# A change to a kernel

A Trainium2 kernel in Tile. Each change is traced through the code before it is run; then its result is given, and at the end why.

## The kernel

This version passes the check below.

~~~python
from contextlib import ExitStack
import concourse.bass as bass
import concourse.tile as tile
from concourse import mybir
from concourse.bass import ds
from concourse.masks import make_identity
from concourse._compat import with_exitstack
F32 = mybir.dt.float32
I32 = mybir.dt.int32
AF = mybir.ActivationFunctionType
ALU = mybir.AluOpType
AX = mybir.AxisListType
PSUM = bass.MemoryType.PSUM
P = 128
H = 16
DH = 16
HB = 32
A = 64
NEG = -1e30
LN_EPS = 1e-05
PERIOD = 16
ROW_MASK = (16, 0)
ROW_MAX = (17, 1)
@with_exitstack
def cond_resid_kernel(
    ctx: ExitStack,
    tc: tile.TileContext,
    x: bass.AP,
    xT: bass.AP,
    fT: bass.AP,
    lens: bass.AP,
    lang: bass.AP,
    subj: bass.AP,
    ptype: bass.AP,
    wq: bass.AP,
    wk: bass.AP,
    wv: bass.AP,
    wo: bass.AP,
    bo: bass.AP,
    bcols: bass.AP,
    ad1: bass.AP,
    ad2: bass.AP,
    adn: bass.AP,
    swT: bass.AP,
    sw: bass.AP,
    sb: bass.AP,
    sbT: bass.AP,
    pw: bass.AP,
    mask_d: bass.AP,
    pool_d: bass.AP,
    tw_d: bass.AP,
    out: bass.AP,
):
    nc = tc.nc
    B, S, D = x.shape
    L = ad1.shape[0]
    NS = swT.shape[0]
    NP = B // 2
    const = ctx.enter_context(tc.tile_pool(name="const", bufs=1))
    io = ctx.enter_context(tc.tile_pool(name="io", bufs=2))
    work = ctx.enter_context(tc.tile_pool(name="work", bufs=2))
    small = ctx.enter_context(tc.tile_pool(name="small", bufs=2))
    ps_s = ctx.enter_context(tc.tile_pool(name="ps_s", bufs=1, space=PSUM))
    ps_av = ctx.enter_context(tc.tile_pool(name="ps_av", bufs=1, space=PSUM))
    ps_g = ctx.enter_context(tc.tile_pool(name="ps_g", bufs=3, space=PSUM))
    def g_tile(name):
        return ps_g.tile([P, 512], F32, tag="g", name=name)
    ctx.enter_context(tc.manual_schedule())
    len_i = const.tile([B, 1], I32, name="len_i")
    nc.sync.dma_start(out=len_i, in_=lens)
    bcols_in = const.tile([P, 12], F32, name="bcols_in")
    nc.sync.dma_start(out=bcols_in, in_=bcols)
    bqs, bks, bvs, bps, bss = (bcols_in[:, 2 * n : 2 * n + 2] for n in range(5))
    pbs, pvs = bcols_in[:, 10:11], bcols_in[:, 11:12]
    wqs = const.tile([P, 2, D], F32, name="wqs")
    wks = const.tile([P, 2, D], F32, name="wks")
    wvs = const.tile([P, 2, D], F32, name="wvs")
    wos = const.tile([P, 2, D], F32, name="wos")
    pws = const.tile([P, 2, A], F32, name="pws")
    ids = const.tile([1, 3, B], I32, name="ids")
    xconst = const.tile([P, D], F32, name="xconst")
    nc.sync.dma_start(out=wqs, in_=wq)
    nc.scalar.dma_start(out=wks, in_=wk)
    pos_i = const.tile([B, S], I32, name="pos_i")
    nc.gpsimd.iota(pos_i, pattern=[[1, S]], base=0, channel_multiplier=0)
    row_i = const.tile([P, 2], I32, name="row_i")
    nc.gpsimd.iota(row_i, pattern=[[P, 2]], base=1, channel_multiplier=1)
    one = const.tile([1, 1], F32, name="one")
    nc.vector.memset(one, 1.0)
    mhalf = const.tile([P, 4], F32, name="mhalf")
    nc.vector.memset(mhalf, -0.5)
    warm = const.tile([1, 1], F32, name="warm")
    nc.scalar.activation(warm, one, AF.Exp)
    rows = const.tile([1, 6, P], F32, name="rows")
    nc.vector.memset(rows, 0.0)
    rv = rows.rearrange("o n (j e) -> o n j e", e=HB)
    for n, (lo, hi) in enumerate(
        ((0, DH), (DH, HB))
        + tuple((r, r + 1) for r in ROW_MASK)
        + tuple((r, r + 1) for r in ROW_MAX)
    ):
        nc.vector.memset(rv[:, n, :, lo:hi], 1.0)
    cols_ps = g_tile("cols_ps")
    for n in range(6):
        nc.tensor.matmul(
            cols_ps[:, n : n + 1], lhsT=rows[:, n, :], rhs=one, start=True, stop=True
        )
    cols = const.tile([P, 6], F32, name="cols")
    nc.vector.tensor_copy(cols, cols_ps[:, 0:6])
    qscale = const.tile([P, 2], F32, name="qscale")
    nc.vector.tensor_scalar(qscale, cols[:, 0:2], 0.25, None, ALU.mult)
    pos = const.tile([B, S], F32, name="pos")
    nc.vector.tensor_copy(pos, pos_i)
    len_f = const.tile([B, 1], F32, name="len_f")
    nc.vector.tensor_copy(len_f, len_i)
    nc.vector.tensor_scalar(pos, pos, len_f, NEG, ALU.is_ge, ALU.mult)
    nc.gpsimd.dma_start(out=mask_d, in_=pos)
    v_bufs, nm_bufs = [], []
    for i in range(3):
        v_ = const.tile([P, 2, H, HB], F32, name=f"vpad{i}")
        nc.gpsimd.memset(v_, 0.0)
        nc.gpsimd.memset(v_[:, :, :, DH : DH + 1], 1.0)
        v_bufs.append(v_)
    ident = const.tile([P, P], F32, name="ident")
    make_identity(nc, ident)
    for i in range(2):
        nm_ = const.tile([P, 2, 2, P], F32, name=f"nmpad{i}")
        nc.gpsimd.memset(nm_, 0.0)
        nm_bufs.append(nm_)
    bcol = const.tile([P, 6], F32, name="bcol")
    qbias = const.tile([P, 2, 2], F32, name="qbias")
    kbias = const.tile([P, 2, 2], F32, name="kbias")
    def shifted(w, shift, name):
        b_ps = g_tile(name)
        for c in range(2):
            for ci in range(2):
                nc.tensor.matmul(
                    b_ps[:, c : c + 1],
                    lhsT=w[:, ci, c * P : (c + 1) * P],
                    rhs=shift[:, ci : ci + 1],
                    start=(ci == 0),
                    stop=(ci == 1),
                )
        return b_ps
    def spread_bias(bias, at, row):
        for u in range(2):
            nc.vector.tensor_tensor(
                bias[:, u, :],
                bcol[:, at : at + 2],
                cols[:, u : u + 1].to_broadcast([P, 2]),
                ALU.mult,
            )
            nc.vector.tensor_tensor(
                bias[:, u, :],
                bias[:, u, :],
                cols[:, row + u : row + u + 1].to_broadcast([P, 2]),
                ALU.add,
            )
    def setup_q():
        ps = shifted(wqs, bss, "bq_ps")
        nc.vector.tensor_tensor(bcol[:, 0:2], ps[:, 0:2], bqs, ALU.add)
        nc.vector.tensor_scalar(bcol[:, 0:2], bcol[:, 0:2], 0.25, None, ALU.mult)
        spread_bias(qbias, 0, 2)
    def setup_k():
        ps = shifted(wks, bps, "bk_ps")
        nc.vector.tensor_tensor(bcol[:, 2:4], ps[:, 0:2], bks, ALU.add)
        spread_bias(kbias, 2, 4)
        for t_, w in ((wvs, wv), (wos, wo), (pws, pw)):
            nc.scalar.dma_start(out=t_, in_=w)
        nc.scalar.dma_start(out=xconst, in_=bo.to_broadcast([P, D]))
    def setup_ks():
        for n, src in enumerate((lang, subj, ptype)):
            nc.sync.dma_start(out=ids[:, n, :], in_=src)
        ps = shifted(wks, bss, "bks_ps")
        nc.vector.tensor_tensor(bcol[:, 4:6], ps[:, 0:2], bks, ALU.add)
    heads = const.tile([P, 8], F32, name="heads")
    vbc = const.tile([P, P], F32, name="vbc")
    bvw = const.tile([P, 2, P], F32, name="bvw")
    def setup_rest():
        nc.vector.memset(heads, 0.0)
        for j in range(4):
            r = slice(j * HB, (j + 1) * HB)
            for u in range(2):
                nc.vector.tensor_copy(
                    heads[r, 4 * u + j : 4 * u + j + 1], cols[r, u : u + 1]
                )
        nc.vector.tensor_copy(bvw, bvs.unsqueeze(2).to_broadcast([P, 2, P]))
        nc.vector.tensor_copy(vbc, pvs.to_broadcast([P, P]))
        xc_ps = g_tile("xc_ps")
        for c in range(2):
            nc.tensor.matmul(
                xc_ps[:, 0:D], lhsT=bvw[:, c, :], rhs=wos[:, c, :],
                start=(c == 0), stop=(c == 1),
            )
        nc.vector.tensor_tensor(xconst, xc_ps[:, 0:D], xconst, ALU.add)
    def setup_pool():
        rcnt3 = const.tile([P, 3, 2], F32, name="rcnt3")
        nc.vector.tensor_copy(rcnt3[:, 0, :], row_i)
        nc.vector.tensor_scalar(
            rcnt3[:, 1, :], rcnt3[:, 0, :], -1.0, float(S + 1), ALU.mult, ALU.add
        )
        nc.vector.memset(rcnt3[:, 2, :], float(S - 1))
        rc3 = const.tile([P, 3, 2], F32, name="rc3")
        nc.vector.reciprocal(rc3, rcnt3)
        for n, (op, sign) in enumerate(
            ((ALU.is_ge, -1), (ALU.is_ge, 1), (ALU.not_equal, 1))
        ):
            m_ = work.tile([P, 2, S + 1], F32, tag="mk", name=f"mk{n}")
            nc.gpsimd.memset(m_[:, :, 0:S], 0.0)
            for q in range(2):
                nc.gpsimd.affine_select(
                    out=m_[:, q, 0:S],
                    in_=m_[:, q, 0:S],
                    compare_op=op,
                    fill=NEG,
                    base=-sign * q * P,
                    pattern=[[sign, S]],
                    channel_multiplier=-sign,
                )
            nc.gpsimd.tensor_copy(m_[:, :, S : S + 1], rc3[:, n, :].unsqueeze(2))
            nc.gpsimd.dma_start(
                out=pool_d[n].rearrange("p (q s) -> p q s", q=2), in_=m_
            )
    setup = {-7: setup_q, -4: setup_k, -3: setup_ks, 2: setup_rest, 4: setup_pool}
    T = {}
    def transposed(b, src, name, copy):
        ps = g_tile(f"{name}_ps{b}").rearrange("p (c s) -> p c s", c=2)
        for cc in range(2):
            for q in range(2):
                nc.tensor.transpose(
                    ps[:, cc, q * P : (q + 1) * P],
                    src[:, q, cc * P : (cc + 1) * P],
                    ident,
                )
        t_ = work.tile([P, 2, S], F32, tag="T", name=f"{name}{b}", bufs=4)
        copy(t_, ps)
        return t_
    def product(b, lhsT, rhs, name):
        n = rhs.shape[2]
        ps = g_tile(f"{name}{b}").rearrange("p (q n) -> p q n", q=2)
        for q in range(2):
            for c in range(2):
                nc.tensor.matmul(
                    ps[:, q, :n], lhsT=lhsT(c, q), rhs=rhs[:, c, :],
                    start=(c == 0), stop=(c == 1),
                )
        return ps
    def bc_q(row):
        return row.unsqueeze(1).to_broadcast([P, 2, row.shape[1]])
    def setup_tw_bias():
        sbTs = const.tile([P, 2, NS], F32, name="sbTs")
        nc.sync.dma_start(out=sbTs, in_=sbT)
        ps = g_tile("tb_ps")
        for c in range(2):
            for i in range(2):
                nc.tensor.matmul(
                    ps[i * A : (i + 1) * A, 0:NS],
                    lhsT=pws[:, c, :],
                    rhs=sbTs[:, c, :],
                    start=(c == 0),
                    stop=(c == 1),
                )
        tb = const.tile([P, NS], F32, name="tb")
        nc.vector.tensor_tensor(tb, ps[:, 0:NS], pbs.to_broadcast([P, NS]), ALU.add)
        T["tb"] = tb
    def setup_tw_load(s):
        sw_ = io.tile([P, 2, D], F32, tag="sw", name=f"sw{s}", bufs=2)
        nc.sync.dma_start(out=sw_, in_=sw[s])
        T["sw", s] = sw_
    def setup_tw(s):
        sw_ = T.pop(("sw", s))
        ps = g_tile(f"tw_ps{s}")
        for ci in range(2):
            for co in range(2):
                nc.tensor.matmul(
                    ps[:, ci * A : (ci + 1) * A],
                    lhsT=sw_[:, co, ci * P : (ci + 1) * P],
                    rhs=pws[:, co, :],
                    start=(co == 0),
                    stop=(co == 1),
                )
        tw = io.tile([P, 2 * A + 1], F32, tag="tws", name=f"tws{s}", bufs=1)
        nc.vector.tensor_tensor(
            tw[:, 0 : 2 * A], ps[:, 0 : 2 * A], pws.rearrange("p c n -> p (c n)"), ALU.add
        )
        nc.vector.tensor_copy(tw[:, 2 * A : 2 * A + 1], T["tb"][:, s : s + 1])
        nc.sync.dma_start(out=tw_d[s], in_=tw)
    def load_T(p):
        for name, src in (("fT", fT), ("xT", xT)):
            t_ = io.tile([P, 2, 2, S], F32, tag=name, name=f"{name}{p}", bufs=3 if name == "fT" else 2)
            queue = nc.scalar if (name, p) == ("xT", 0) else nc.sync
            queue.dma_start(out=t_, in_=src[p])
            T[name, p] = t_
    def load_x(p):
        xs = io.tile([P, 2, 2, D], F32, tag="xs", name=f"xs{p}")
        for i in range(2):
            nc.sync.dma_start(
                out=xs[:, i], in_=x[2 * p + i].rearrange("(q p) d -> p q d", p=P)
            )
        nc.gpsimd.tensor_tensor(
            xs.rearrange("p b q d -> p (b q) d"),
            xs.rearrange("p b q d -> p (b q) d"),
            xconst.unsqueeze(1).to_broadcast([P, 4, D]),
            ALU.add,
        )
        T["xbo", p] = xs
    def load_adapter(p, i):
        b = 2 * p + i
        if i == 0:
            T["a2", p] = io.tile([P, D], F32, tag="a2", name=f"a2_{p}")
        il = nc.sync.value_load(ids[0:1, 0, b : b + 1], min_val=0, max_val=L - 1)
        a1 = io.tile([P, 2 * A + 1], F32, tag="a1", name=f"a1_{b}", bufs=3)
        nc.sync.dma_start(out=a1, in_=ad1[ds(il, 1)].rearrange("o p n -> (o p) n"))
        nc.sync.dma_start(
            out=T["a2", p][i * A : (i + 1) * A, :],
            in_=ad2[ds(il, 1)].rearrange("o p n -> (o p) n"),
        )
        an = io.tile([P, 3 * D], F32, tag="an", name=f"an{b}", bufs=3)
        nc.sync.dma_start(out=an, in_=adn[ds(il, 1)].to_broadcast([P, 3 * D]))
        T["a1", b], T["an", b] = a1, an
    def load_subject(p):
        for b in (2 * p, 2 * p + 1):
            is_ = nc.sync.value_load(ids[0:1, 1, b : b + 1], min_val=0, max_val=NS - 1)
            ws = io.tile([P, 2, D], F32, tag="ws", name=f"ws{b}", bufs=3)
            nc.sync.dma_start(out=ws, in_=swT[ds(is_, 1)].rearrange("o p c n -> (o p) c n"))
            wb = io.tile([P, D], F32, tag="wb", name=f"wb{b}", bufs=3)
            nc.sync.dma_start(out=wb, in_=sb[ds(is_, 1)].to_broadcast([P, D]))
            tw = io.tile([P, 2 * A + 1], F32, tag="tw", name=f"tw{b}", bufs=3)
            nc.sync.dma_start(out=tw, in_=tw_d[ds(is_, 1)].rearrange("o p n -> (o p) n"))
            T["ws", b], T["wb", b], T["tw", b] = ws, wb, tw
    def load_pool(p):
        for b in (2 * p, 2 * p + 1):
            ip = nc.sync.value_load(ids[0:1, 2, b : b + 1], min_val=0, max_val=2)
            mk = work.tile([P, 2, S + 1], F32, tag="mk", name=f"mk_{b}")
            nc.sync.dma_start(
                out=mk,
                in_=pool_d[ds(ip, 1)].rearrange("o p (q s) -> (o p) q s", q=2),
            )
            T["mk", b] = mk
    def proj_ps(p, w, src, c, name):
        ps = g_tile(f"{name}{p}_{c}")
        for ci in range(2):
            nc.tensor.matmul(
                ps,
                lhsT=w[:, ci, c * P : (c + 1) * P],
                rhs=T[src, p][:, ci].rearrange("p b s -> p (b s)"),
                start=(ci == 0),
                stop=(ci == 1),
            )
        return ps
    def spread(ps, dst, c, scale, bias):
        for u in range(2):
            nc.scalar.activation(
                dst[:, u, c].rearrange("p b s -> p (b s)"),
                ps,
                AF.Identity,
                bias=bias[:, u, c : c + 1],
                scale=scale[:, u : u + 1],
            )
    def proj_q(p, c):
        if c == 0:
            T["q", p] = work.tile([P, 2, 2, 2, S], F32, tag="q", name=f"q{p}")
            T["qc", p] = work.tile([P, 2, 2, S], F32, tag="qc", name=f"qc{p}", bufs=1)
        ps = proj_ps(p, wqs, "fT", c, "qps")
        spread(ps, T["q", p], c, qscale, qbias)
        nc.vector.tensor_scalar(
            T["qc", p][:, c].rearrange("p b s -> p (b s)"),
            ps, 0.25, bcol[:, c : c + 1], ALU.mult, ALU.add,
        )
    def proj_k(p, c):
        if c == 0:
            T["k", p] = work.tile([P, 2, 2, 2, S], F32, tag="k", name=f"k{p}")
        ps = proj_ps(p, wks, "xT", c, "kps")
        spread(ps, T["k", p], c, cols, kbias)
        if c == 1:
            for u in range(2):
                nc.sync.dma_start(
                    out=T["k", p][ROW_MASK[u] : P : HB, u].rearrange(
                        "p c b s -> p c (b s)"
                    ),
                    in_=mask_d[2 * p : 2 * p + 2, :]
                    .rearrange("b s -> (b s)")
                    .unsqueeze(0)
                    .unsqueeze(0)
                    .to_broadcast([4, 2, 2 * S]),
                )
    def proj_ks(p, c):
        if c == 0:
            T["prod", p] = work.tile([P, 2, 2, S], F32, tag="prod", name=f"prod{p}", bufs=1)
        ps = proj_ps(p, wks, "fT", c, "ksps")
        nc.vector.scalar_tensor_tensor(
            T["prod", p][:, c].rearrange("p b s -> p (b s)"),
            ps,
            bcol[:, 4 + c : 5 + c],
            T["qc", p][:, c].rearrange("p b s -> p (b s)"),
            ALU.add,
            ALU.mult,
        )
    def own(p, i):
        b = 2 * p + i
        ps = g_tile(f"own_ps{b}")[:, 0:32].rearrange("p (q h) -> p q h", q=2)
        for q in range(2):
            for c in range(2):
                nc.tensor.matmul(
                    ps[:, q, c * 8 : (c + 1) * 8],
                    lhsT=T["prod", p][:, c, i, q * P : (q + 1) * P],
                    rhs=heads,
                    start=True,
                    stop=True,
                )
        t_ = small.tile([P, 2, H], F32, tag="own", name=f"own{b}")
        nc.vector.tensor_copy(t_, ps)
        T["own", b] = t_
    def proj_v(p, i):
        b = 2 * p + i
        ps = product(
            b, lambda c, q: T["xT", p][:, c, i, q * P : (q + 1) * P], wvs, "v_ps"
        )
        vp = v_bufs[b % 3]
        nc.scalar.copy(
            vp[:, :, :, 0:DH], ps.rearrange("p q (h e) -> p q h e", e=DH)
        )
    def s1(p, i, n):
        b, (c, u) = 2 * p + i, divmod(n, 2)
        if n == 0:
            T["nmx", b] = small.tile([P, 2, 2, 2, 4], F32, tag="nmx", name=f"nmx{b}")
        ps = ps_s.tile([P, 2048], F32, tag="s", name=f"s1_{b}_{n}").rearrange(
            "p (j q s) -> p j q s", j=4, q=2
        )
        for q in range(2):
            for j in range(4):
                r = slice(j * HB, (j + 1) * HB)
                nc.tensor.matmul(
                    ps[:, j, q, :],
                    lhsT=T["q", p][r, u, c, i, q * P : (q + 1) * P],
                    rhs=T["k", p][r, u, c, i, :],
                    start=True,
                    stop=True,
                )
        nc.vector.tensor_reduce(
            T["nmx", b][:, :, c, u, :].rearrange("p q j -> p j q"),
            ps,
            AX.X,
            ALU.max,
            negate=True,
        )
    def maxima(p, i):
        b = 2 * p + i
        nm = nm_bufs[b % 2]
        nmv = nm[:, :, :, 0:8]
        ow = T["own", b].rearrange("p q (c e) -> p q c e", c=2)
        nmx = T["nmx", b].rearrange("p q c u j -> p q c (u j)")
        for q in range(2):
            nc.vector.scalar_tensor_tensor(
                nmv[:, q], ow[:, q], -1.0, nmx[:, q], ALU.mult, ALU.min
            )
        nc.vector.tensor_tensor(ow, ow, nmv, ALU.add)
        eown = small.tile([P, 2, H], F32, tag="eown", name=f"eown{b}")
        nc.scalar.activation(eown, T["own", b], AF.Exp)
        T["eown", b] = eown
    def max_rows(p, i):
        b = 2 * p + i
        nm = nm_bufs[b % 2]
        ps = g_tile(f"nm_ps{b}").rearrange("p (c s) -> p c s", c=2)
        for c in range(2):
            for q in range(2):
                nc.tensor.transpose(ps[:, c, q * P : (q + 1) * P], nm[:, q, c, :], ident)
        t_ = small.tile([8, 2, S], F32, tag="nmT", name=f"nmT{b}")
        nc.scalar.copy(t_, ps[0:8])
        for u in range(2):
            nc.sync.dma_start(
                out=T["q", p][ROW_MAX[u] : P : HB, u, :, i, :], in_=t_[4 * u : 4 * u + 4]
            )
    def self_values(p, i):
        b = 2 * p + i
        ps = product(
            b, lambda c, q: T["fT", p][:, c, i, q * P : (q + 1) * P], wvs, "vs_ps"
        )
        vse = work.tile([P, 2, H, DH], F32, tag="vse", name=f"vse{b}")
        nc.vector.tensor_tensor(
            vse,
            ps.rearrange("p q (h e) -> p q h e", e=DH),
            T["eown", b].unsqueeze(3).to_broadcast([P, 2, H, DH]),
            ALU.mult,
        )
        T["vse", b] = vse
    def s2(p, i, n):
        b, (c, u) = 2 * p + i, divmod(n, 2)
        ps = ps_s.tile([P, 2048], F32, tag="s", name=f"s2_{b}_{n}").rearrange(
            "p (j k s) -> p j k s", j=4, k=2
        )
        for k in range(2):
            for j in range(4):
                r = slice(j * HB, (j + 1) * HB)
                nc.tensor.matmul(
                    ps[:, j, k, :],
                    lhsT=T["k", p][r, u, c, i, k * P : (k + 1) * P],
                    rhs=T["q", p][r, u, c, i, :],
                    start=True,
                    stop=True,
                )
        e = work.tile([P, 4, 2, S], F32, tag="e", name=f"e{b}_{n}")
        nc.scalar.activation(e, ps, AF.Exp)
        T["e", b, n] = e
    def av(p, i, n):
        b, (c, u) = 2 * p + i, divmod(n, 2)
        if u == 0:
            T["av", b] = ps_av.tile([P, 2, S], F32, tag="av", name=f"av{b}_{c}")
        ps, e = T["av", b], T.pop(("e", b, n))
        for k in range(2):
            for j in range(4):
                nc.tensor.matmul(
                    ps[j * HB : (j + 1) * HB, u, :],
                    lhsT=v_bufs[b % 3][:, k, c * 8 + u * 4 + j, :],
                    rhs=e[:, j, k, :],
                    start=(k == 0),
                    stop=(k == 1),
                )
        if u == 1:
            t_ = work.tile([P, 2, S], F32, tag="avT", name=f"avT{b}_{c}")
            nc.scalar.copy(t_, ps)
            T["avT", b, c] = t_
    def av_back(p, i, c):
        b = 2 * p + i
        ps = g_tile(f"av2_ps{b}_{c}").rearrange("p (q n) -> p q n", q=2)
        t_ = T.pop(("avT", b, c))
        for q in range(2):
            for u in range(2):
                nc.tensor.transpose(
                    ps[:, q, u * P : (u + 1) * P], t_[:, u, q * P : (q + 1) * P], ident
                )
        pv_ = ps.rearrange("p q (h e) -> p q h e", e=HB)
        if c == 0:
            T["z", b] = small.tile([P, 2, H], F32, tag="zs", name=f"zs{b}")
        h = slice(c * 8, (c + 1) * 8)
        vse, z = T["vse", b], T["z", b]
        nc.vector.tensor_tensor(vse[:, :, h], pv_[:, :, :, 0:DH], vse[:, :, h], ALU.add)
        nc.vector.tensor_tensor(
            z[:, :, h], pv_[:, :, :, DH], T["eown", b][:, :, h], ALU.add
        )
        if c == 1:
            nc.vector.reciprocal(z, z)
            att = work.tile([P, 2, D], F32, tag="att", name=f"att{b}", bufs=1)
            nc.vector.tensor_tensor(
                att.rearrange("p q (h e) -> p q h e", e=DH),
                vse,
                z.unsqueeze(3).to_broadcast([P, 2, H, DH]),
                ALU.mult,
            )
            T["att", b] = att
    def att_T(p, i):
        b = 2 * p + i
        T["attT", b] = transposed(b, T.pop(("att", b)), "attT", nc.scalar.copy)
    def out_proj(p, i):
        b = 2 * p + i
        t_, an = T.pop(("attT", b)), T["an", b]
        ps = product(b, lambda c, q: t_[:, c, q * P : (q + 1) * P], wos, "o_ps")
        x1 = work.tile([P, 2, D], F32, tag="x1", name=f"x1_{b}", bufs=3)
        nc.vector.tensor_tensor(x1, ps, T["xbo", p][:, i], ALU.add)
        x1c = work.tile([P, 2, D], F32, tag="y", name=f"x1c{b}", bufs=3)
        nc.gpsimd.tensor_tensor(x1c, x1, bc_q(an[:, 2 * D : 3 * D]), ALU.add)
        T["x1", b], T["y", b] = x1, x1c
    def x1_T(p, i):
        b = 2 * p + i
        x1 = T.pop(("x1", b))
        T["x1T", b] = transposed(b, x1, "x1T", nc.scalar.copy)
        x1b = work.tile([P, 2, D], F32, tag="x2", name=f"x1b{b}", bufs=3)
        nc.gpsimd.tensor_tensor(x1b, x1, bc_q(T["an", b][:, D : 2 * D]), ALU.add)
        T["x2", b] = x1b
    def hidden(p):
        ps = g_tile(f"h_ps{p}")[:, 0:S]
        for c in range(2):
            for i in range(2):
                b = 2 * p + i
                nc.tensor.matmul(
                    ps[i * A : (i + 1) * A, :],
                    lhsT=T["a1", b][:, c * A : (c + 1) * A],
                    rhs=T["x1T", b][:, c, :],
                    start=(c == 0),
                    stop=(c == 1),
                )
        h = work.tile([P, S], F32, tag="hT", name=f"hT{p}")
        for i in range(2):
            r = slice(i * A, (i + 1) * A)
            nc.scalar.activation(
                h[r, :], ps[r, :], AF.Relu, bias=T["a1", 2 * p + i][r, 2 * A : 2 * A + 1]
            )
        T["h", p] = h
    def adapted(p):
        pss = [
            g_tile(f"y_ps{2 * p + i}").rearrange("p (q n) -> p q n", q=2)
            for i in range(2)
        ]
        h, a2 = T.pop(("h", p)), T.pop(("a2", p))
        for q in range(2):
            for i in range(2):
                r = slice(i * A, (i + 1) * A)
                nc.tensor.matmul(
                    pss[i][:, q, :],
                    lhsT=h[r, q * P : (q + 1) * P],
                    rhs=a2[r, :],
                    start=True,
                    stop=True,
                )
        for i in range(2):
            y = T["y", 2 * p + i]
            nc.vector.tensor_tensor(y, pss[i], y, ALU.add)
    def norm_stats(p):
        mv = small.tile([P, 4, nc.vector.BN_AGGR_DIM], F32, tag="mv", name=f"mv{p}")
        for i in range(2):
            for q in range(2):
                st = small.tile(
                    [P, nc.vector.BN_STATS_DIM], F32, tag="st", name=f"st{p}_{i}_{q}"
                )
                nc.vector.bn_stats(st, T["y", 2 * p + i][:, q, :])
                nc.vector.bn_aggr(mv[:, 2 * i + q, :], st)
        rstd = small.tile([P, 4], F32, tag="rstd", name=f"rstd{p}")
        nc.gpsimd.tensor_scalar(rstd, mv[:, :, 1], LN_EPS, None, ALU.add)
        nc.gpsimd.tensor_tensor(rstd, rstd, mhalf, ALU.pow)
        T["mv", p], T["rstd", p] = mv, rstd
    def norm(p, i):
        b = 2 * p + i
        y, x2, an = T.pop(("y", b)), T["x2", b], T["an", b]
        mv, rstd = T["mv", p], T["rstd", p]
        for q in range(2):
            n = 2 * i + q
            nc.vector.scalar_tensor_tensor(
                y[:, q, :], y[:, q, :], mv[:, n, 0:1], an[:, 0:D],
                ALU.subtract, ALU.mult,
            )
            nc.vector.scalar_tensor_tensor(
                x2[:, q, :], y[:, q, :], rstd[:, n : n + 1], x2[:, q, :],
                ALU.mult, ALU.add,
            )
    def x2_T(p, i):
        b = 2 * p + i
        x2 = T.pop(("x2", b))
        T["x2T", b] = transposed(b, x2, "x2T", nc.scalar.copy)
        x2b = work.tile([P, 2, D], F32, tag="x3", name=f"x2b{b}", bufs=4)
        nc.gpsimd.tensor_tensor(x2b, x2, bc_q(T["wb", b]), ALU.add)
        T["x3", b] = x2b
    def subject(p, i):
        b = 2 * p + i
        t_ = T["x2T", b]
        ps = product(b, lambda c, q: t_[:, c, q * P : (q + 1) * P], T["ws", b], "z_ps")
        nc.vector.tensor_tensor(T["x3", b], ps, T["x3", b], ALU.add)
    def pool_hidden(p):
        ps = g_tile(f"t_ps{p}")[:, 0:S]
        for c in range(2):
            for i in range(2):
                b = 2 * p + i
                nc.tensor.matmul(
                    ps[i * A : (i + 1) * A, :],
                    lhsT=T["tw", b][:, c * A : (c + 1) * A],
                    rhs=T["x2T", b][:, c, :],
                    start=(c == 0),
                    stop=(c == 1),
                )
        th = work.tile([P, S], F32, tag="th", name=f"th{p}", bufs=1)
        for i in range(2):
            r = slice(i * A, (i + 1) * A)
            nc.scalar.activation(
                th[r, :], ps[r, :], AF.Tanh, bias=T["tw", 2 * p + i][r, 2 * A : 2 * A + 1]
            )
        T["th", p] = th
    def pool_scores(p):
        th = T.pop(("th", p))
        for i in range(2):
            b = 2 * p + i
            r = slice(i * A, (i + 1) * A)
            ps = g_tile(f"sc_ps{b}")[:, 0:S]
            nc.tensor.matmul(ps, lhsT=vbc[r, :], rhs=th[r, :], start=True, stop=True)
            mb = work.tile([P, 2, S], F32, tag="mb", name=f"mb{b}")
            nc.vector.tensor_tensor(mb, bc_q(ps), T["mk", b][:, :, 0:S], ALU.add)
            T["mb", b] = mb
    def pool_softmax(p, i):
        b = 2 * p + i
        mb = T["mb", b]
        nmx = small.tile([P, 2], F32, tag="pnmx", name=f"pnmx{b}")
        nc.vector.tensor_reduce(nmx, mb, AX.X, ALU.max, negate=True)
        z = small.tile([P, 2], F32, tag="pz", name=f"pz{b}")
        for q in range(2):
            nc.scalar.activation(
                mb[:, q, :], mb[:, q, :], AF.Exp,
                bias=nmx[:, q : q + 1], accum_out=z[:, q : q + 1],
            )
        nc.vector.reciprocal(z, z)
        nc.vector.tensor_tensor(z, z, T["mk", b][:, :, S], ALU.mult)
        T["pz", b] = z
    def pr_T(p, i):
        b = 2 * p + i
        T["prT", b] = transposed(b, T.pop(("mb", b)), "prT", nc.scalar.copy)
    def pooled(p, i):
        b = 2 * p + i
        t_, x3, z = T.pop(("prT", b)), T.pop(("x3", b)), T.pop(("pz", b))
        ps = product(b, lambda c, q: t_[:, c, q * P : (q + 1) * P], x3, "p_ps")
        for q in range(2):
            nc.vector.scalar_tensor_tensor(
                x3[:, q, :], ps[:, q, :], z[:, q : q + 1], x3[:, q, :],
                ALU.mult, ALU.add,
            )
        nc.sync.dma_start(out=out[b].rearrange("(q p) d -> p q d", p=P), in_=x3)
    stages = []
    def at(slot, fn, *args, order=2):
        stages.append((slot, order, len(stages), fn, args))
    at(-14, load_T)
    at(-6, proj_q, 0)
    at(-5, proj_q, 1)
    at(-4, proj_k, 0)
    at(-3, proj_k, 1)
    at(0, proj_v, 0)
    at(1, proj_ks, 0)
    at(4, proj_ks, 1)
    at(5, proj_v, 1)
    at(6, own, 0, order=3)
    at(7, own, 1)
    at(10, self_values, 0)
    at(19, self_values, 1)
    for i in range(2):
        o = 8 * i
        for n in range(4):
            at(o + 2 * n, s1, i, n, order=0)
            at(o + 11 + 2 * n, s2, i, n, order=0)
            at(o + 12 + 2 * n, av, i, n, order=1)
        at(o + 7, maxima, i, order=1)
        at(o + 8, max_rows, i, order=1)
        at(o + 15, av_back, i, 0)
        at(o + 19, av_back, i, 1)
        at(o + 20, att_T, i, order=3)
        at(o + 21, out_proj, i, order=3)
    at(12, load_x)
    at(18, load_adapter, 0)
    at(26, load_adapter, 1)
    at(24, x1_T, 0)
    at(31, x1_T, 1, order=3)
    at(33, hidden)
    at(34, adapted)
    at(30, load_subject)
    at(35, norm_stats)
    for i in range(2):
        at(36 + i, norm, i)
        at(37 + i, x2_T, i, order=3)
        at(39 + 2 * i, subject, i)
    at(34, load_pool)
    at(40, pool_hidden)
    at(41, pool_scores, order=3)
    for i in range(2):
        at(42, pool_softmax, i)
        at(44, pr_T, i, order=3)
        at(46 + i, pooled, i)
    stages.sort(key=lambda s: s[:3])
    first, final = stages[0][0], stages[-1][0]
    for n in range(first, final + PERIOD * (NP - 1) + 1):
        todo = []
        if n in setup:
            setup[n]()
        if n == 1:
            setup_tw_bias()
        if 1 <= n < 1 + NS:
            setup_tw_load(n - 1)
        for p in range(NP):
            rel = n - PERIOD * p
            todo += [s[1:] + (p,) for s in stages if s[0] == rel]
        todo.sort(key=lambda s: (s[0], s[-1], s[1]))
        for _, _, fn, args, p in todo:
            fn(p, *args)
        if 3 <= n < 3 + NS:
            setup_tw(n - 3)
def kernel(**inputs):
    import numpy as np
    import concourse.bacc as bacc
    from concourse.bass_utils import run_bass_kernel_spmd
    v = {n: np.asarray(a) for n, a in inputs.items()}
    B, S, D = v["x"].shape
    L, _, _ = v["L1_cond_W1"].shape
    NS = v["L2_cond_weight"].shape[0]
    def paired(a):
        return a.reshape(B // 2, 2, S, 2, P).transpose(0, 4, 3, 1, 2)
    def halves(a):
        return a.reshape(2, P, -1).transpose(1, 0, 2)
    order = np.arange(D).reshape(2, 4, 2, DH).transpose(0, 2, 1, 3).reshape(D)
    ad1 = np.zeros((L, P, 2 * A + 1), v["L1_cond_W1"].dtype)
    ad1[:, :, 0:A] = v["L1_cond_W1"][:, 0:P]
    ad1[:, :, A : 2 * A] = v["L1_cond_W1"][:, P : 2 * P]
    ad1[:, 0:A, 2 * A] = v["L1_cond_b1"]
    ad1[:, A : 2 * A, 2 * A] = v["L1_cond_b1"]
    cols = (
        v["L0_cond_bq"],
        v["L0_cond_bk"],
        v["L0_cond_bv"][order],
        v["L0_cond_b_prev"],
        v["L0_cond_b_self"],
        np.tile(v["L3_cond_b1"], 2),
        np.tile(v["L3_cond_v"], 2),
    )
    bcols = np.concatenate([a.reshape(-1, P).T for a in cols], axis=1)
    laid = {
        "x": v["x"],
        "xT": paired(v["x"]),
        "fT": paired(v["fside_BxSxS_0"]),
        "lens": v["itok_B_18_1004"].reshape(B, 1),
        "lang": v["itok_B_0_8"].reshape(1, B),
        "subj": v["itok_B_0_7"].reshape(1, B),
        "ptype": v["itok_B_0_2"].reshape(1, B),
        "wq": halves(v["L0_cond_Wq"]),
        "wk": halves(v["L0_cond_Wk"]),
        "wv": halves(v["L0_cond_Wv"][:, order]),
        "wo": halves(v["L0_cond_Wo"][order]),
        "bo": v["L0_cond_bo"].reshape(1, D),
        "bcols": bcols,
        "ad1": ad1,
        "ad2": v["L1_cond_W2"],
        "adn": np.concatenate(
            [v["L1_cond_gamma"], v["L1_cond_beta"], v["L1_cond_b2"]], axis=1
        ),
        "swT": v["L2_cond_weight"]
        .transpose(0, 2, 1)
        .reshape(NS, 2, P, D)
        .transpose(0, 2, 1, 3),
        "sw": v["L2_cond_weight"].reshape(NS, 2, P, D).transpose(0, 2, 1, 3),
        "sb": v["L2_cond_bias"],
        "sbT": halves(v["L2_cond_bias"].T),
        "pw": halves(v["L3_cond_W1"]),
    }
    nc = bacc.Bacc("TRN2", target_bir_lowering=False, num_devices=1)
    arrays, args = {}, []
    for n, a in laid.items():
        a = np.ascontiguousarray(a)
        arrays[f"in_{n}"] = a
        args.append(
            nc.dram_tensor(
                f"in_{n}", a.shape, mybir.dt.from_np(a.dtype), kind="ExternalInput"
            ).ap()
        )
    args.append(nc.dram_tensor("mask_d", (B, S), F32, kind="Internal").ap())
    args.append(
        nc.dram_tensor("pool_d", (3, P, 2 * (S + 1)), F32, kind="Internal").ap()
    )
    args.append(
        nc.dram_tensor("tw_d", (NS, P, 2 * A + 1), F32, kind="Internal").ap()
    )
    args.append(nc.dram_tensor("out_0", (B, S, D), F32, kind="ExternalOutput").ap())
    with tile.TileContext(nc) as tc:
        cond_resid_kernel(tc, *args)
    r = run_bass_kernel_spmd(nc, [arrays], core_ids=[0])
    return r.results[0]["out_0"]
~~~

## The check

Each version is built for the chip and then run in the instruction-level simulator with its race detector on. The run must end, and the outputs must be finite and agree with the reference within bounds. A version can fail by a data race, a semaphore race, a deadlock, NaN or inf, wrong values, a read of memory that it has not written, or a refusal by the build. The simulator fills memory that was never written with NaN and refuses most reads of bytes that still belong to an earlier tile. Tile gives a tile its slot at its first write; tiles of one tag take their slots in the order in which the code first writes them, while other ready work may be reordered; a deadlock over slots is found when the kernel is built.

## Change 1, to the kernel above

~~~diff
--- before.py
+++ after.py
@@ -19,7 +19,6 @@
 NEG = -1e30
 LN_EPS = 1e-05
 PERIOD = 16
-ROW_MASK = (16, 0)
 ROW_MAX = (17, 1)
 @with_exitstack
 def cond_resid_kernel(
@@ -46,7 +45,6 @@
     sb: bass.AP,
     sbT: bass.AP,
     pw: bass.AP,
-    mask_d: bass.AP,
     pool_d: bass.AP,
     tw_d: bass.AP,
     out: bass.AP,
@@ -66,8 +64,8 @@
     def g_tile(name):
         return ps_g.tile([P, 512], F32, tag="g", name=name)
     ctx.enter_context(tc.manual_schedule())
-    len_i = const.tile([B, 1], I32, name="len_i")
-    nc.sync.dma_start(out=len_i, in_=lens)
+    len_i = const.tile([P, B], I32, name="len_i")
+    nc.sync.dma_start(out=len_i, in_=lens.to_broadcast([P, B]))
     bcols_in = const.tile([P, 12], F32, name="bcols_in")
     nc.sync.dma_start(out=bcols_in, in_=bcols)
     bqs, bks, bvs, bps, bss = (bcols_in[:, 2 * n : 2 * n + 2] for n in range(5))
@@ -81,7 +79,7 @@
     xconst = const.tile([P, D], F32, name="xconst")
     nc.sync.dma_start(out=wqs, in_=wq)
     nc.scalar.dma_start(out=wks, in_=wk)
-    pos_i = const.tile([B, S], I32, name="pos_i")
+    pos_i = const.tile([P, S], I32, name="pos_i")
     nc.gpsimd.iota(pos_i, pattern=[[1, S]], base=0, channel_multiplier=0)
     row_i = const.tile([P, 2], I32, name="row_i")
     nc.gpsimd.iota(row_i, pattern=[[P, 2]], base=1, channel_multiplier=1)
@@ -91,40 +89,42 @@
     nc.vector.memset(mhalf, -0.5)
     warm = const.tile([1, 1], F32, name="warm")
     nc.scalar.activation(warm, one, AF.Exp)
-    rows = const.tile([1, 6, P], F32, name="rows")
+    rows = const.tile([1, 2, P], F32, name="rows")
     nc.vector.memset(rows, 0.0)
     rv = rows.rearrange("o n (j e) -> o n j e", e=HB)
-    for n, (lo, hi) in enumerate(
-        ((0, DH), (DH, HB))
-        + tuple((r, r + 1) for r in ROW_MASK)
-        + tuple((r, r + 1) for r in ROW_MAX)
-    ):
+    for n, (lo, hi) in enumerate(((0, DH), (DH, HB))):
         nc.vector.memset(rv[:, n, :, lo:hi], 1.0)
     cols_ps = g_tile("cols_ps")
-    for n in range(6):
+    for n in range(2):
         nc.tensor.matmul(
             cols_ps[:, n : n + 1], lhsT=rows[:, n, :], rhs=one, start=True, stop=True
         )
-    cols = const.tile([P, 6], F32, name="cols")
-    nc.vector.tensor_copy(cols, cols_ps[:, 0:6])
+    cols = const.tile([P, 2], F32, name="cols")
+    nc.vector.tensor_copy(cols, cols_ps[:, 0:2])
     qscale = const.tile([P, 2], F32, name="qscale")
-    nc.vector.tensor_scalar(qscale, cols[:, 0:2], 0.25, None, ALU.mult)
-    pos = const.tile([B, S], F32, name="pos")
+    nc.vector.tensor_scalar(qscale, cols, 0.25, None, ALU.mult)
+    pos = const.tile([P, S], F32, name="pos")
     nc.vector.tensor_copy(pos, pos_i)
-    len_f = const.tile([B, 1], F32, name="len_f")
+    len_f = const.tile([P, B], F32, name="len_f")
     nc.vector.tensor_copy(len_f, len_i)
-    nc.vector.tensor_scalar(pos, pos, len_f, NEG, ALU.is_ge, ALU.mult)
-    nc.gpsimd.dma_start(out=mask_d, in_=pos)
+    row_f = const.tile([P, 2], F32, name="row_f")
+    nc.vector.tensor_copy(row_f, row_i)
+    mcol = const.tile([P, 2, B], F32, name="mcol")
+    for k in range(2):
+        nc.vector.tensor_scalar(
+            mcol[:, k, :], len_f, row_f[:, k : k + 1], None, ALU.is_ge
+        )
+    ones = const.tile([4, 2, S], F32, name="ones")
+    nc.vector.memset(ones, 1.0)
     v_bufs, nm_bufs = [], []
     for i in range(3):
         v_ = const.tile([P, 2, H, HB], F32, name=f"vpad{i}")
         nc.gpsimd.memset(v_, 0.0)
-        nc.gpsimd.memset(v_[:, :, :, DH : DH + 1], 1.0)
         v_bufs.append(v_)
     ident = const.tile([P, P], F32, name="ident")
     make_identity(nc, ident)
     for i in range(2):
-        nm_ = const.tile([P, 2, 2, P], F32, name=f"nmpad{i}")
+        nm_ = const.tile([P, 2, P], F32, name=f"nmpad{i}")
         nc.gpsimd.memset(nm_, 0.0)
         nm_bufs.append(nm_)
     bcol = const.tile([P, 6], F32, name="bcol")
@@ -142,7 +142,7 @@
                     stop=(ci == 1),
                 )
         return b_ps
-    def spread_bias(bias, at, row):
+    def spread_bias(bias, at):
         for u in range(2):
             nc.vector.tensor_tensor(
                 bias[:, u, :],
@@ -150,21 +150,15 @@
                 cols[:, u : u + 1].to_broadcast([P, 2]),
                 ALU.mult,
             )
-            nc.vector.tensor_tensor(
-                bias[:, u, :],
-                bias[:, u, :],
-                cols[:, row + u : row + u + 1].to_broadcast([P, 2]),
-                ALU.add,
-            )
     def setup_q():
         ps = shifted(wqs, bss, "bq_ps")
         nc.vector.tensor_tensor(bcol[:, 0:2], ps[:, 0:2], bqs, ALU.add)
         nc.vector.tensor_scalar(bcol[:, 0:2], bcol[:, 0:2], 0.25, None, ALU.mult)
-        spread_bias(qbias, 0, 2)
+        spread_bias(qbias, 0)
     def setup_k():
         ps = shifted(wks, bps, "bk_ps")
         nc.vector.tensor_tensor(bcol[:, 2:4], ps[:, 0:2], bks, ALU.add)
-        spread_bias(kbias, 2, 4)
+        spread_bias(kbias, 2)
         for t_, w in ((wvs, wv), (wos, wo), (pws, pw)):
             nc.scalar.dma_start(out=t_, in_=w)
         nc.scalar.dma_start(out=xconst, in_=bo.to_broadcast([P, D]))
@@ -195,7 +189,7 @@
         nc.vector.tensor_tensor(xconst, xc_ps[:, 0:D], xconst, ALU.add)
     def setup_pool():
         rcnt3 = const.tile([P, 3, 2], F32, name="rcnt3")
-        nc.vector.tensor_copy(rcnt3[:, 0, :], row_i)
+        nc.vector.tensor_copy(rcnt3[:, 0, :], row_f)
         nc.vector.tensor_scalar(
             rcnt3[:, 1, :], rcnt3[:, 0, :], -1.0, float(S + 1), ALU.mult, ALU.add
         )
@@ -291,6 +285,21 @@
             queue = nc.scalar if (name, p) == ("xT", 0) else nc.sync
             queue.dma_start(out=t_, in_=src[p])
             T[name, p] = t_
+    def mask_keys(p):
+        xm, eng = T["xT", p], nc.vector if p == 0 else nc.gpsimd
+        for i in range(2):
+            b = 2 * p + i
+            first = io.tile([P, 2, S], F32, tag="first", name=f"first{b}", bufs=1)
+            for c in range(2):
+                eng.tensor_scalar(
+                    first[:, c], pos, len_f[:, b : b + 1], xm[:, c, i, 0:1],
+                    ALU.is_ge, ALU.mult,
+                )
+            eng.scalar_tensor_tensor(
+                xm[:, :, i, :], bc_q(pos), len_f[:, b : b + 1], xm[:, :, i, :],
+                ALU.is_lt, ALU.mult,
+            )
+            eng.tensor_tensor(xm[:, :, i, :], xm[:, :, i, :], first, ALU.add)
     def load_x(p):
         xs = io.tile([P, 2, 2, D], F32, tag="xs", name=f"xs{p}")
         for i in range(2):
@@ -372,18 +381,6 @@
             T["k", p] = work.tile([P, 2, 2, 2, S], F32, tag="k", name=f"k{p}")
         ps = proj_ps(p, wks, "xT", c, "kps")
         spread(ps, T["k", p], c, cols, kbias)
-        if c == 1:
-            for u in range(2):
-                nc.sync.dma_start(
-                    out=T["k", p][ROW_MASK[u] : P : HB, u].rearrange(
-                        "p c b s -> p c (b s)"
-                    ),
-                    in_=mask_d[2 * p : 2 * p + 2, :]
-                    .rearrange("b s -> (b s)")
-                    .unsqueeze(0)
-                    .unsqueeze(0)
-                    .to_broadcast([4, 2, 2 * S]),
-                )
     def proj_ks(p, c):
         if c == 0:
             T["prod", p] = work.tile([P, 2, 2, S], F32, tag="prod", name=f"prod{p}", bufs=1)
@@ -417,28 +414,34 @@
             b, lambda c, q: T["xT", p][:, c, i, q * P : (q + 1) * P], wvs, "v_ps"
         )
         vp = v_bufs[b % 3]
-        nc.scalar.copy(
-            vp[:, :, :, 0:DH], ps.rearrange("p q (h e) -> p q h e", e=DH)
+        for k in range(2):
+            nc.scalar.activation(
+                vp[:, k, :, 0:DH],
+                ps[:, k].rearrange("p (h e) -> p h e", e=DH),
+                AF.Identity,
+                scale=mcol[:, k, b : b + 1],
+            )
+        nc.gpsimd.tensor_copy(
+            vp[:, :, :, DH], mcol[:, :, b : b + 1].to_broadcast([P, 2, H])
         )
     def s1(p, i, n):
-        b, (c, u) = 2 * p + i, divmod(n, 2)
+        b, (c, q) = 2 * p + i, divmod(n, 2)
         if n == 0:
             T["nmx", b] = small.tile([P, 2, 2, 2, 4], F32, tag="nmx", name=f"nmx{b}")
         ps = ps_s.tile([P, 2048], F32, tag="s", name=f"s1_{b}_{n}").rearrange(
-            "p (j q s) -> p j q s", j=4, q=2
-        )
-        for q in range(2):
-            for j in range(4):
-                r = slice(j * HB, (j + 1) * HB)
-                nc.tensor.matmul(
-                    ps[:, j, q, :],
-                    lhsT=T["q", p][r, u, c, i, q * P : (q + 1) * P],
-                    rhs=T["k", p][r, u, c, i, :],
-                    start=True,
-                    stop=True,
-                )
+            "p (j u s) -> p j u s", j=4, u=2
+        )
+        for j in range(4):
+            r = slice(j * HB, (j + 1) * HB)
+            nc.tensor.matmul(
+                ps[:, j],
+                lhsT=T["qc", p][r, c, i, q * P : (q + 1) * P],
+                rhs=T["k", p][r, :, c, i, :],
+                start=True,
+                stop=True,
+            )
         nc.vector.tensor_reduce(
-            T["nmx", b][:, :, c, u, :].rearrange("p q j -> p j q"),
+            T["nmx", b][:, q, c].rearrange("p u j -> p j u"),
             ps,
             AX.X,
             ALU.max,
@@ -446,31 +449,30 @@
         )
     def maxima(p, i):
         b = 2 * p + i
-        nm = nm_bufs[b % 2]
-        nmv = nm[:, :, :, 0:8]
-        ow = T["own", b].rearrange("p q (c e) -> p q c e", c=2)
-        nmx = T["nmx", b].rearrange("p q c u j -> p q c (u j)")
-        for q in range(2):
-            nc.vector.scalar_tensor_tensor(
-                nmv[:, q], ow[:, q], -1.0, nmx[:, q], ALU.mult, ALU.min
-            )
-        nc.vector.tensor_tensor(ow, ow, nmv, ALU.add)
+        for u in range(2):
+            nc.sync.dma_start(out=T["k", p][ROW_MAX[u] : P : HB, u, :, i, :], in_=ones)
+        nm = nm_bufs[b % 2][:, :, 0:H]
+        ow = T["own", b]
+        nmx = T["nmx", b].rearrange("p q c u j -> p q (c u j)")
+        nc.vector.scalar_tensor_tensor(nm, ow, -1.0, nmx, ALU.mult, ALU.min)
+        nc.vector.tensor_tensor(ow, ow, nm, ALU.add)
         eown = small.tile([P, 2, H], F32, tag="eown", name=f"eown{b}")
         nc.scalar.activation(eown, T["own", b], AF.Exp)
         T["eown", b] = eown
     def max_rows(p, i):
         b = 2 * p + i
         nm = nm_bufs[b % 2]
-        ps = g_tile(f"nm_ps{b}").rearrange("p (c s) -> p c s", c=2)
+        ps = g_tile(f"nm_ps{b}")[:, 0:S]
+        for q in range(2):
+            nc.tensor.transpose(ps[:, q * P : (q + 1) * P], nm[:, q, :], ident)
+        t_ = small.tile([H, S], F32, tag="nmT", name=f"nmT{b}")
+        nc.scalar.copy(t_, ps[0:H])
         for c in range(2):
-            for q in range(2):
-                nc.tensor.transpose(ps[:, c, q * P : (q + 1) * P], nm[:, q, c, :], ident)
-        t_ = small.tile([8, 2, S], F32, tag="nmT", name=f"nmT{b}")
-        nc.scalar.copy(t_, ps[0:8])
-        for u in range(2):
-            nc.sync.dma_start(
-                out=T["q", p][ROW_MAX[u] : P : HB, u, :, i, :], in_=t_[4 * u : 4 * u + 4]
-            )
+            for u in range(2):
+                h = 8 * c + 4 * u
+                nc.sync.dma_start(
+                    out=T["q", p][ROW_MAX[u] : P : HB, u, c, i, :], in_=t_[h : h + 4]
+                )
     def self_values(p, i):
         b = 2 * p + i
         ps = product(
@@ -704,6 +706,7 @@
     def at(slot, fn, *args, order=2):
         stages.append((slot, order, len(stages), fn, args))
     at(-14, load_T)
+    at(-12, mask_keys)
     at(-6, proj_q, 0)
     at(-5, proj_q, 1)
     at(-4, proj_k, 0)
@@ -798,7 +801,7 @@
         "x": v["x"],
         "xT": paired(v["x"]),
         "fT": paired(v["fside_BxSxS_0"]),
-        "lens": v["itok_B_18_1004"].reshape(B, 1),
+        "lens": v["itok_B_18_1004"].reshape(1, B),
         "lang": v["itok_B_0_8"].reshape(1, B),
         "subj": v["itok_B_0_7"].reshape(1, B),
         "ptype": v["itok_B_0_2"].reshape(1, B),
@@ -832,7 +835,6 @@
                 f"in_{n}", a.shape, mybir.dt.from_np(a.dtype), kind="ExternalInput"
             ).ap()
         )
-    args.append(nc.dram_tensor("mask_d", (B, S), F32, kind="Internal").ap())
     args.append(
         nc.dram_tensor("pool_d", (3, P, 2 * (S + 1)), F32, kind="Internal").ap()
     )
~~~

### Trace

1. Diff in order.
- `ROW_MASK` and `mask_d` go.
- `len_i` becomes `[P, B]`, filled by a broadcast DMA; `pos_i` becomes `[P, S]`.
- `rows`/`cols` shrink from 6 to 2; `qscale` reads all of `cols`.
- `len_f` and `pos` are widened; `row_f`, `mcol` `[P,2,B]` and `ones` `[4,2,S]` are new.
- The `vpad` column DH is no longer preset to 1; `nmpad` becomes `[P,2,P]`.
- `spread_bias` loses its row add.
- `mask_keys` is new at slot -12, with tag `first`, bufs=1.
- `proj_k` loses its mask DMA.
- `proj_v` scales by `mcol` and writes column DH.
- `s1` loops over (c, q) and reads `qc` instead of `q`.
- `maxima` writes ones into `k`; `max_rows` uses one `[16, S]` tile.
- The host passes `lens` as `(1, B)`.

2. Setup. `rows[:, n, :]` for n = 0, 1 gives `cols` its two half masks. `spread` indexes `scale[:, u : u + 1]` and `spread_bias` indexes `cols[:, u : u + 1]`, so no column from 2 to 5 is still read. `row_i` has base 1, so `row_f[:, k]` holds 1..128 and 129..256. `mcol` is `len >= s+1`, that is s < len, the complement of the old `pos >= len`. `len_i` and `pos_i` are both written before their copies. `rcnt3[:, 0, :]` gets the same numbers from `row_f`.

3. `mask_keys`. `first[:, c] = (pos >= len) * x[.., 0]` has shape [128, 256]. Then `xm[:, :, i, :]` `[P,2,S]` is multiplied by `pos < len`, with `bc_q(pos)` of the same shape, and `first` is added. Can the in-place write destroy column 0 before it is read as a scalar? `first` is completed by earlier traced instructions, and the tracked dependencies order the in-place write behind them. Masked keys thus repeat key 0, which leaves the row maximum unchanged for len >= 1. For len = 0 it is merely a finite upper bound. The readers of `xT` are `proj_k` and `proj_v`, at -4 and later, after slot -12. For p > 0 the engine is GpSimd and all operands are in SBUF. The Trainium skill does not say whether GpSimd takes `scalar_tensor_tensor`, so this form stays a small risk.

4. `proj_v`. `vp[:, k, :, 0:DH]` is `[P,16,16]` and the PSUM view is the same. The scale is a `[P,1]` operand, allowed by the ScalarE affine. Column DH gets `mcol[:, :, b]` from GpSimd, an SBUF-to-SBUF copy. Numerator and denominator both drop masked keys. The three `vpad` tiles are persistent, so reuse at b+3 is ordered by tracked accesses.

5. `s1` arithmetic. The lhsT is 32 rows of `qc`, holding both heads of the pair. The rhs `k[r, :, c, i, :]` is `[32, 2, 256]`, with rows 16-31 zero for u=0 and rows 0-15 zero for u=1. Each product is one head's score. The output is 512 fp32 = 2048 bytes = bank j exactly. Four row tiles write four different banks, which matches the PSUM page of the Trainium skill on different row tiles. The reduce gives `[P, j, u]` into `nmx[:, q, c]` permuted to j, u. Head index 8c+4u+j agrees with `(c u j)`, with `heads` column `4u+j`, and with `h = 8c + 4u`.

6. Ones rows. Would a 1 in row 17 of u=0 spoil `s1`, given that `qc` row 17 is nonzero? `maxima` at o+7 writes only index i, after `s1` at o..o+6, and the write-after-read is tracked. `s2` at o+11 then contracts 1 with the negated maximum that `max_rows` put in the same row of `q`. Rows 17+32j and 1+32j stay below 128. The other spare rows are zero in both tensors.

7. Buffers: does a moved read outlive its slot? The tag `qc` is `bufs=1`: `T["qc", p] = work.tile(... name=f"qc{p}", bufs=1)`. Its first write is the VectorE `tensor_scalar` in `proj_q(p, 0)` at slot -6; for p=1 that is n = 16-6 = 10. Before the change the last reader of `qc0` was `proj_ks(0, 1)` at n=4, which left room. Now `s1(0, 1, n)` reads it at n = 8, 10, 12 and 14.

8. Queues at n=10. Order 0 emits `s1(0,1,1)`. Order 2 emits `self_values(0,0)`, then `proj_q(1,0)`, whose VectorE write needs the only `qc` slot. That slot is released only after the matmuls of `s1(0,1,3)` at n=14. Those matmuls need the single `ps_s` slot (`bufs=1`, 4 banks), which passes through `s1(0,1,2)` at n=12. That tile is freed by its `tensor_reduce` on VectorE, written after the blocked `tensor_scalar`. The chain is: VectorE `qc1` write, then release of `qc0`, then PE `s1(0,1,3)`, then release of `s1(0,1,2)`'s tile, then VectorE reduce, behind the `qc1` write. It is a cycle when VectorE keeps written order.

9. Could reordering undo it? Tracing n=11..14 with VectorE free to pass: `s2(0,0,·)` and `av(0,0,·)` need no `g` tile, so `s1(0,1,3)` could be reached and the cycle would open. But the kernel enters `tc.manual_schedule()`, and the depths of `fT`, `q` and `k` fit written order. `fT` has 3 buffers because its last read is at 19 and with two the slot would be rewritten at 18. `q` is rewritten at 26 after its last read at 25; `k` at 28 after 25. `qc` breaks the pattern, 10 against 14. How strictly that context keeps order is not printed. B is not printed either, but the `p == 0` branch implies NP > 1.

10. Space. `nmpad` loses 2 KiB, `rows` 2 KiB and `nmT` 2 KiB; `ones` adds 2 KiB and `first` 2 KiB. The small tiles `row_f` and `mcol` add little, so there is no growth that matters. PSUM stays at 4+1+3 = 8 banks.

11. Weighing. The masking arithmetic, indices and banks come out right. The single `qc` buffer now has readers four slots past its next first write, with the freeing work behind the blocked write on the same engine. The forecast is a slot deadlock found at build. The remaining doubt is a scheduler that lets later VectorE work overtake.

Verdict before the run: it deadlocks (chance of passing: 12 in 100).

### Result

The version was refused by the build.

~~~text
ValueError: I-333: Engine Pool is invalid for TensorScalarPtr instruction. Must be DVE. A scalar_tensor_tensor runs only on the Vector engine (DVE), and the compiler refuses the program. Use nc.vector.scalar_tensor_tensor
  line 846, in kernel: cond_resid_kernel(tc, *args)
  line 769, in cond_resid_kernel: fn(p, *args)
  line 298, in mask_keys: eng.scalar_tensor_tensor(
~~~

## Trying a fix

The message refuses `eng.scalar_tensor_tensor` in `mask_keys` (its line 298), because that instruction runs only on VectorE. The change's line `nc.vector if p == 0 else nc.gpsimd` selects GpSimd for p >= 1; step 3 had left this form open as a risk. Every masking instruction therefore goes to VectorE, which one line supplies. No other printed GpSimd call uses this form. The refusal came while the code was being traced, before slots were assigned, so the `qc` cycle of steps 7 and 8 still stands: `qc1` is written at 10, `s1` reads `qc0` until 14. It needs a second buffer, 4 KiB per partition. To pay for it, `first` shares the idle `mb` slots (2 KiB) and `ones` keeps one row set, broadcast over c (1 KiB).

~~~diff
--- before.py
+++ after.py
@@ -115,5 +115,5 @@
             mcol[:, k, :], len_f, row_f[:, k : k + 1], None, ALU.is_ge
         )
-    ones = const.tile([4, 2, S], F32, name="ones")
+    ones = const.tile([4, S], F32, name="ones")
     nc.vector.memset(ones, 1.0)
     v_bufs, nm_bufs = [], []
@@ -287,8 +287,8 @@
             T[name, p] = t_
     def mask_keys(p):
-        xm, eng = T["xT", p], nc.vector if p == 0 else nc.gpsimd
+        xm, eng = T["xT", p], nc.vector
         for i in range(2):
             b = 2 * p + i
-            first = io.tile([P, 2, S], F32, tag="first", name=f"first{b}", bufs=1)
+            first = work.tile([P, 2, S], F32, tag="mb", name=f"first{b}")
             for c in range(2):
                 eng.tensor_scalar(
@@ -370,5 +370,5 @@
         if c == 0:
             T["q", p] = work.tile([P, 2, 2, 2, S], F32, tag="q", name=f"q{p}")
-            T["qc", p] = work.tile([P, 2, 2, S], F32, tag="qc", name=f"qc{p}", bufs=1)
+            T["qc", p] = work.tile([P, 2, 2, S], F32, tag="qc", name=f"qc{p}")
         ps = proj_ps(p, wqs, "fT", c, "qps")
         spread(ps, T["q", p], c, qscale, qbias)
@@ -451,5 +451,8 @@
         b = 2 * p + i
         for u in range(2):
-            nc.sync.dma_start(out=T["k", p][ROW_MAX[u] : P : HB, u, :, i, :], in_=ones)
+            nc.sync.dma_start(
+                out=T["k", p][ROW_MAX[u] : P : HB, u, :, i, :],
+                in_=ones.unsqueeze(1).to_broadcast([4, 2, S]),
+            )
         nm = nm_bufs[b % 2][:, :, 0:H]
         ow = T["own", b]
~~~

VectorE accepts the refused form. With two `qc` slots, `qc2` is first written at 26, after the last read of `qc0` at 14, so the cycle opens. `mb` is live at 9 to 12 modulo 16 and `first` at 4, so they never compete. The SBUF total comes out slightly below the original kernel's. The remaining risks are a miscounted total, the broadcast DMA source, and the never-run activation scales and two-head matmuls. Chance of passing: 80 in 100.

The patched version passed the check.

The run confirms that the patched version builds and agrees with the reference; it was not run on a chip. The engine line cures the fault. It gives up the change's GpSimd masking for p >= 1. The second `qc` buffer, `first` under tag `mb` and the broadcast of `ones` were not tested alone, so neither the slot cycle nor the need for that space is proven.

## Why change 1 failed

The deciding rule is that an instruction form must be legal on every engine that the code can choose for it, and the builder allows this form on VectorE alone. It comes from the refusal itself. Before the change nothing exercised it: every `scalar_tensor_tensor` was issued through `nc.vector`, and GpSimd received other forms. The p = 0 call keeps to that, so the failure needs NP of at least 2, which the error itself shows.

On a chip. The build refuses this version, so no program exists and nothing reaches a chip.

The trace in hindsight. Step 3 met the very line, named the engine for p > 0 and left the form as a "small risk". The printed code gave a hint: every other such call uses `nc.vector`, while the GpSimd calls are `tensor_tensor`, `tensor_scalar`, `tensor_copy` and the like. That pattern does not prove the rule, but it made this the one method called in `mask_keys` that the kernel issues nowhere else on GpSimd. Step 11 then dropped it from the ranking.

The slot cycle of steps 7 to 9 was not reached, because tracing stopped earlier. Its slot numbers hold. The patched version gives `qc` two buffers and so lacks that hazard; whether the build would have reported the cycle is not shown. Step 3's claim that masked keys which repeat key 0 leave the row maximum unchanged for len >= 1 stands.

To carry over. When a change picks the engine with a variable, check each instruction form called through it against every engine it can name, and treat a form that the kernel elsewhere issues only on `nc.vector` as unproven on GpSimd, since `scalar_tensor_tensor` is refused there at build.
